# A change to a kernel

A Trainium2 kernel in raw Bass. Each change is traced through the code before it is run; then its result is given, and at the end why.

## The inputs

From the reference program:

~~~python
kernel_name = 'mk_pixart_resid_d2_seqx_r8_7ea5da'
~~~

The reference program's inputs, by name, type and shape:

~~~text
x: float32 [2, 512, 128]
cond_1024: float32 [2, 128]
ctx_1024: float32 [2, 77, 128]
mask_BxS_bf0: bool [2, 512]
mask_BxS2_bf0: bool [2, 77]
L0_xcond_attn1_wq: float32 [128, 1024]
L0_xcond_attn1_wk: float32 [128, 1024]
L0_xcond_attn1_wv: float32 [128, 1024]
L0_xcond_attn1_wo: float32 [1024, 128]
L0_xcond_attn1_bo: float32 [128]
L0_xcond_attn2_wq: float32 [128, 1024]
L0_xcond_attn2_wk: float32 [128, 1024]
L0_xcond_attn2_wv: float32 [128, 1024]
L0_xcond_attn2_wo: float32 [1024, 128]
L0_xcond_attn2_bo: float32 [128]
L0_xcond_ff_w1: float32 [128, 1024]
L0_xcond_ff_b1: float32 [1024]
L0_xcond_ff_w2: float32 [512, 128]
L0_xcond_ff_b2: float32 [128]
L0_xcond_norm1_w: float32 [128, 256]
L0_xcond_norm1_b: float32 [256]
L0_xcond_norm2_w: float32 [128, 256]
L0_xcond_norm2_b: float32 [256]
L0_xcond_norm3_w: float32 [128, 256]
L0_xcond_norm3_b: float32 [256]
L0_ffn_positions: int32 [128]
L0_ffn_theta: float32 [32]
L0_ffn_gamma1: float32 [128]
L0_ffn_gamma2: float32 [128]
L0_ffn_q_w: float32 [128, 1024]
L0_ffn_q_b: float32 [1024]
L0_ffn_k_w: float32 [128, 1024]
L0_ffn_k_b: float32 [1024]
L0_ffn_v_w: float32 [128, 1024]
L0_ffn_v_b: float32 [1024]
L0_ffn_o_w: float32 [1024, 128]
L0_ffn_o_b: float32 [128]
L0_ffn_router_w: float32 [128, 31]
L0_ffn_router_b: float32 [31]
L0_ffn_sh_w1: float32 [128, 128]
L0_ffn_sh_b1: float32 [128]
L0_ffn_sh_w2: float32 [128, 128]
L0_ffn_sh_b2: float32 [128]
L0_ffn_re_w1: float32 [31, 128, 128]
L0_ffn_re_b1: float32 [31, 128]
L0_ffn_re_w2: float32 [31, 128, 128]
L0_ffn_re_b2: float32 [31, 128]
L1_xcond_n1_w: float32 [6, 256, 128]
L1_xcond_n1_b: float32 [6, 256]
L1_xcond_n2_w: float32 [6, 256, 128]
L1_xcond_n2_b: float32 [6, 256]
L1_xcond_n3_w: float32 [6, 256, 128]
L1_xcond_n3_b: float32 [6, 256]
L1_xcond_qkv_w: float32 [6, 384, 128]
L1_xcond_so_w: float32 [6, 128, 128]
L1_xcond_cq_w: float32 [6, 128, 128]
L1_xcond_ck_w: float32 [6, 128, 128]
L1_xcond_cv_w: float32 [6, 128, 128]
L1_xcond_co_w: float32 [6, 128, 128]
L1_xcond_f1_w: float32 [6, 512, 128]
L1_xcond_f1_b: float32 [6, 512]
L1_xcond_f2_w: float32 [6, 128, 512]
L1_xcond_f2_b: float32 [6, 128]
L1_ffn_gate_w: float32 [64, 128]
L1_ffn_gate_bias: float32 [64]
L1_ffn_We_gate: float32 [64, 128, 64]
L1_ffn_We_up: float32 [64, 128, 64]
L1_ffn_We_down: float32 [64, 64, 128]
L1_ffn_Ws_gate: float32 [128, 64]
L1_ffn_Ws_up: float32 [128, 64]
L1_ffn_Ws_down: float32 [64, 128]
~~~

## The kernel

This version passes the check below. Parts that the changes do not touch are left out, as marked.

~~~python
from contextlib import ExitStack
import numpy as np
import concourse.bass as bass
from concourse import mybir
ALU = mybir.AluOpType
ACT = mybir.ActivationFunctionType
AX = mybir.AxisListType
F32 = mybir.dt.float32
BF16 = mybir.dt.bfloat16
I32 = mybir.dt.int32
U8 = mybir.dt.uint8
P = 128
B = 2
S = 512
TB = S // P
# ... lines 16 to 22 left out
EPS = 1e-5
# ... lines 24 to 36 left out
class Chain:
    def __init__(self, eng, sem):
        self.eng, self.sem, self.base, self.n = eng, sem, 0, 0
    def step(self, ins):
        ins.then_inc(self.sem, 1)
        self.n += 1
        return ins
    def after(self, ins):
        self.step(ins)
        self.eng.wait_ge(self.sem, self.base + self.n)
# ... lines 47 to 53 left out
def rstd_steps(c, dve, m, n, rms):
    seed_steps(c, dve, m, n, rms)
    y, t, u = m.rs[:, 0:n], m.lnt[:, 0:n], m.lnu[:, 0:n]
    v = m.lnv[:, 0:n]
    for _ in range(3):
        c.after(dve.tensor_tensor(t, y, y, ALU.mult))
        c.after(dve.scalar_tensor_tensor(u, t, -0.5, v, ALU.mult, ALU.mult))
        c.after(dve.scalar_tensor_tensor(y, u, 1.5, y, ALU.add, ALU.mult))
def seed_steps(c, dve, m, n, rms):
    v, y, t = m.lnv[:, 0:n], m.rs[:, 0:n], m.lnt[:, 0:n]
    mean, var = m.mv[:, 0:n, 0], m.mv[:, 0:n, 1]
    if rms:
        c.after(dve.tensor_tensor(t, mean, mean, ALU.mult))
        c.after(dve.scalar_tensor_tensor(v, t, EPS, var, ALU.add, ALU.add))
    else:
        c.after(dve.tensor_scalar(v, var, EPS, None, ALU.add))
    c.after(dve.tensor_scalar(t.bitcast(I32), v.bitcast(I32), 1, None, ALU.arith_shift_right))
    c.after(dve.tensor_scalar(y.bitcast(I32), t.bitcast(I32), -1.0, float(RSQRT_MAGIC), ALU.mult, ALU.add))
def newton_steps(c, eng, m, n):
    v, y, t, u = m.lnv[:, 0:n], m.rs[:, 0:n], m.lnt[:, 0:n], m.lnu[:, 0:n]
# ... lines 74 to 78 left out
def norm_steps(c, dve, m, src, dst, n, rms=False, row=None, apart=None):
# ... lines 80 to 82 left out
        ins = dve.bn_stats(m.st[:, t, :], src(t))
# ... lines 84 to 86 left out
    for t in range(n):
        ins = dve.bn_aggr(m.mv[:, t, :], m.st[:, t, :])
        c.after(ins) if t == n - 1 else c.step(ins)
    rstd_steps(c, dve, m, n, rms)
    for t in range(n):
        if rms:
            ins = dve.scalar_tensor_tensor(dst(t), src(t), m.rs[:, t:t + 1], row, ALU.mult, ALU.mult)
        else:
            ins = dve.tensor_scalar(dst(t), src(t), m.mv[:, t, 0:1], m.rs[:, t:t + 1], ALU.subtract, ALU.mult)
# ... lines 96 to 102 left out
def build(nc, a, debug=None):
    ctx = ExitStack()
    with ctx:
        def sb(name, shape, dt=F32):
            return ctx.enter_context(nc.sbuf_tensor(name, shape, dt))
        taken = []
        def sem(name):
            taken.append(nc.alloc_semaphore(name=name))
            return taken[-1]
# ... lines 112 to 116 left out
        m.sb, m.sem = sb, sem
# ... lines 118 to 122 left out
        m.mv = sb("mv", [P, T, 2])
        m.lnv = sb("lnv", [P, T])
        m.lnt = sb("lnt", [P, T])
        m.lnu = sb("lnu", [P, T])
        m.rs = sb("rs", [P, T])
# ... lines 128 to 137 left out
        m.pair = sb("pair", [P, 4 * S])
# ... lines 139 to 163 left out
def finish(nc, a, m):
    stored = m.sem("stored")
# ... lines 166 to 170 left out
def set_affine(c, dve, m, normb, first, count):
    emb = m.ps[:, 7, 0:4 * count].rearrange("p (k s b) -> p k s b", s=2, b=B)
    aff = m.aff[:, first:first + count]
    for b in range(B):
        c.after(dve.tensor_tensor(aff[:, :, :, b], emb[:, :, :, b], normb[:, first:first + count, :], ALU.add))
    c.after(dve.tensor_scalar(aff[:, :, 0, :], aff[:, :, 0, :], 1.0, None, ALU.add))
def embed(pe, m, normw, count, done):
    emb = m.ps[:, 7, 0:4 * count].rearrange("p (k b) -> p k b", b=B)
    for k in range(2 * count):
        last = pe.matmul(emb[:, k, :], lhsT=normw[:, k * P:(k + 1) * P], rhs=m.condT[:], start=True, stop=True)
    last.then_inc(done, 1)
class Opening:
    def __init__(self, m, a, loads):
        self.m, self.a, self.loads = m, a, loads
        self.tables_loaded, self.x_loaded, self.cond_loaded, self.rows_loaded, self.ctx_loaded, self.ident_set, \
            self.ident_made, self.emb_done, self.order, self.aff_ready, self.reduced, self.zeroed, \
            self.masked, self.row_order = \
            (m.sem("start_" + s) for s in ("tables_loaded", "x_loaded", "cond_loaded", "rows_loaded", "ctx_loaded",
# ... lines 189 to 216 left out
        for one in (m.ident, m.identb):
# ... lines 218 to 299 left out
def norm_block(nc, m, name, k=None, first=None, add_row=None, rms_row=None, to_y=False,
               first_only=False, loads=None, later=None):
    order = m.sem(name + "_order")
    xn_ready, turned, hT_ready = m.sem(name + "_xn"), m.sem(name + "_turned"), m.sem(name + "_hT")
    emb_done, tables = m.sem(name + "_emb"), m.sem(name + "_tables")
# ... lines 305 to 350 left out
class Norm:
    def __init__(self, m, name, b, k=None, rms_row=None, add_row=None, src=None, dst=None):
        self.m, self.b, self.k, self.rms_row, self.add_row = m, b, k, rms_row, add_row
        self.src, self.dst = m.y if src is None else src, m.xn if dst is None else dst
        self.order, self.xn_ready, self.turned, self.hT_ready = \
            (m.sem(f"{name}_{s}") for s in ("order", "xn_ready", "turned", "hT_ready"))
    def begin(self, dve):
        self.c = Chain(dve, self.order)
    def stats(self, dve):
# ... lines 360 to 363 left out
        for t in range(TB):
            ins = dve.bn_aggr(m.mv[:, t, :], m.st[:, t, :])
            c.after(ins) if t == TB - 1 else c.step(ins)
    def root(self, dve, part):
# ... lines 368 to 370 left out
        else:
            y, t, u, v = m.rs[:, 0:TB], m.lnt[:, 0:TB], m.lnu[:, 0:TB], m.lnv[:, 0:TB]
# ... lines 373 to 375 left out
    def apply(self, dve):
        m, b, c = self.m, self.b, self.c
        for t in range(TB):
            k = b * TB + t
            if self.rms_row is not None:
                ins = dve.scalar_tensor_tensor(self.dst[:, k, :], self.src[:, k, :], m.rs[:, t:t + 1], m.rows[:, self.rms_row, :],
                                               ALU.mult, ALU.mult)
            else:
                ins = dve.tensor_scalar(self.dst[:, k, :], self.src[:, k, :], m.mv[:, t, 0:1], m.rs[:, t:t + 1],
# ... lines 385 to 402 left out
def self_attention_block(nc, m, name, w, w_loaded, rope=None, bias=None, tail=None, opening=None):
    causal = rope is not None
    sem = lambda s: m.sem(f"{name}_{s}")
    raw_ready, cos_done, sin_done, q_ready, k_ready = \
        (sem(s) for s in ("raw_ready", "cos_done", "sin_done", "q_ready", "k_ready"))
    swapped = [sem("q_swapped"), sem("k_swapped")]
    s_done, max_done, exp_done, inverted, p_ready = \
        (sem(s) for s in ("s_done", "max_done", "exp_done", "inverted", "p_ready"))
    pv_done, cT_ready = sem("pv_done"), sem("cT_ready")
    ring = Mem()
    ring.filled = {bank: sem(f"filled{bank}") for bank in (4, 5, 7)}
    ring.emptied = {bank: sem(f"emptied{bank}") for bank in (4, 5, 7)}
# ... lines 415 to 438 left out
    with nc.sbuf_tensor(name + "_q", [P, 3, S], F32) as qT, \
# ... lines 440 to 478 left out
        def _(pe):
# ... lines 480 to 491 left out
            def project(n, what):
                if n not in begun:
                    begun.append(n)
                    for (first, _), loaded in zip(W_PARTS, w_loaded):
# ... lines 496 to 735 left out
def cross_attention_block(nc, m, name, w, w_loaded, head, tail):
    sem = lambda s: m.sem(f"{name}_{s}")
    kp_done, vp_done, zeroed, k_ready, v_ready = \
        (sem(s) for s in ("kp_done", "vp_done", "zeroed", "k_ready", "v_ready"))
    s_done, nm_ready, shifted, exp_done, weigh_order, p_ready = \
        (sem(s) for s in ("s_done", "nm_ready", "shifted", "exp_done", "weigh_order", "p_ready"))
    p_turned, pT_ready, pv_done, cT_ready = (sem(s) for s in ("p_turned", "pT_ready", "pv_done", "cT_ready"))
    RING = (4, 5, 6, 7)
    filled = {bank: sem(f"filled{bank}") for bank in RING}
    emptied = {bank: sem(f"emptied{bank}") for bank in RING}
# ... lines 746 to 969 left out
def load_pairs(sp, w, source, w_loaded):
    for (p0, p1), loaded in zip(W_PARTS, w_loaded):
        sp.dma_start(w[:, p0:p1, :], source[:, p0:p1, :]).then_inc(loaded, 16)
def stage_a(nc, a, m):
    w1_loaded = [m.sem(f"A1_w_loaded{i}") for i in range(3)]
    w2_loaded = [m.sem(f"A2_w_loaded{i}") for i in range(3)]
    later_loaded = m.sem("later_loaded")
    C4 = 4
    sem = lambda s: m.sem("A3_" + s)
    loaded, g_done, a_done, gelu_done, u_ready, f_done, y_added = \
        (sem(s) for s in ("loaded", "g_done", "a_done", "gelu_done", "u_ready", "f_done", "y_added"))
    norm2 = [Norm(m, f"A2n{b}", b, k=1, add_row=R_BO2) for b in range(B)]
    norm3 = [Norm(m, f"A3n{b}", b, k=2, add_row=R_FB2) for b in range(B)]
    with nc.sbuf_tensor("A3_w1", [P, 8 * P], F32) as w1, nc.sbuf_tensor("A3_b1", [P, 8], F32) as b1, \
# ... lines 984 to 997 left out
        feed_forward_a(nc, m, w1, b1, w2, loaded, g_done, a_done, gelu_done, u_ready, f_done, y_added, later_loaded,
# ... lines 999 to 1020 left out
def feed_forward_a(nc, m, w1, b1, w2, loaded, g_done, a_done, gelu_done, u_ready, f_done, y_added, later_loaded,
                   head):
    C4 = 4
    with nc.sbuf_tensor("A3_g", [P, 2, S], F32) as g, nc.sbuf_tensor("A3_u", [P, B, C4, S], F32) as u, \
# ... lines 1025 to 1066 left out
        def _(dve):
# ... lines 1068 to 1082 left out
            c = Chain(dve, y_added)
# ... lines 1084 to 1089 left out
def stage_b(nc, a, m, e):
    w_loaded = m.sem("B_w_loaded")
    wa_loaded = [m.sem(f"B1_w_loaded{i}") for i in range(3)]
# ... lines 1093 to 1108 left out
class Router(Norm):
    def __init__(self, m, name, e, small, b):
        super().__init__(m, name, b, rms_row=R_G2)
        self.e = e
        self.logits_done, self.l_ready, self.e_done, self.gates_ready, self.g_turned, self.gT_ready = \
            (m.sem(f"{name}_{s}") for s in ("logits_done", "l_ready", "e_done", "gates_ready", "g_turned", "gT_ready"))
        at = 0
# ... lines 1116 to 1215 left out
QUAD = 4
QUADS = H // QUAD
VW = P // QUAD
# ... lines 1219 to 1282 left out
VECTOR = (
    {"MAX": [594, 603, 648, 662, 670, 679, 687, 714, 722, 730, 739, 783, 792, 805, 820, 834, 846, 859, 867,
# ... lines 1285 to 1291 left out
     "SEED2": [1811],
# ... lines 1293 to 1299 left out
     "SEED3": [2534],
     "FEED_BACK": [2715],
     "STATS1": [305],
     "SEED1": [325],
# ... lines 1304 to 1311 left out
    {"MAX": [289, 297, 308, 316, 324, 332, 342, 350, 364, 372, 380, 388, 406, 414, 422, 440, 452, 460, 471,
# ... lines 1313 to 1319 left out
     "SEED2": [1590],
# ... lines 1321 to 1327 left out
     "SEED3": [2232],
     "FEED_BACK": [2414],
     "STATS1": [0],
     "SEED1": [26],
# ... lines 1332 to 1374 left out
     "GELU": [2318, 2340, 2348, 2356],
     "NORM1": [97],
     "PART_Q": [181],
     "V": [205],
     "PART_K": [193],
     "PART_Q2": [229],
     "PART_K2": [217]},
)
GPSIMD = (
    {"VX": [1856],
     "BIAS": [2573],
     "ADD_K": [474],
     "REST_K": [494],
     "LAST_K": [515]},
    {"VX": [1635],
     "BIAS": [2277],
     "ADD_K": [167],
     "REST_K": [200],
     "LAST_K": [224]},
)
SYNC = (
    {"STACK_MAX": [872, 1098, 1331, 1534],
     "PART_Q": [459],
     "PART_K": [495],
     "PART_Q2": [477],
     "LAST_Q": [489],
     "PART_K2": [515],
     "LAST_K": [529]},
    {"STACK_MAX": [484, 669, 982, 1160],
     "PART_Q": [188],
     "PART_K": [206],
     "PART_Q2": [236],
     "LAST_Q": [254],
# ... lines 1408 to 1413 stand in the diff
ROWS_STACKED = 6 * B * 16
def hits(slots, s):
    return [i for i, x in enumerate(slots) if x == s]
def last_reader(n, i):
    at = TENSOR[n % B]
    if i == 0:
        slots = [(at["Q"][k], ("q", n, k)) for k in range(2)] + [(at["K"][k], ("k", n, k)) for k in range(2)]
        return max(slots + [(at["V"][0], ("v", n))])[1]
    if i == 1:
        return max((at["CQ"][k], ("cq", n, k)) for k in range(2))[1]
    return max((at["FEED"][k], ("ff", n, k)) for k in range(4))[1]
def timeline(tables):
    return sorted({(n * WINDOW + s, n, s) for n in range(UNITS) for slots in tables[n % B].values() for s in slots})
def fixed(n):
    return 2 if n < UNITS - 1 else 1
def turns_aside(n, t):
    return n % B == 1 and t % 2 == 1 and n < UNITS - 1
D_STRIDE = 30
D_EXPERTS = 300
STEPS_D = PAIR_D + 1
ROUTE_PARTS = 12
def experts_plan():
    last = [(UNITS - B + b) * WINDOW + VECTOR[b]["FEED_BACK"][0] for b in range(B)]
    plan = {"PE": [], "ACT": [], "DVE": []}
    begin = 0
    for b in range(B):
        at = last[b]
        plan["DVE"].append((at + 6, "norm", b, 0))
        plan["PE"].append((at + 66, "turn_norm", b, 0))
        plan["ACT"].append((at + 76, "copy_norm", b, 0))
        plan["PE"].append((at + 84, "logits", b, 0))
        plan["ACT"].append((at + 94, "sigmoid", b, 0))
        for i in range(ROUTE_PARTS):
            plan["DVE"].append((at + 104 + 14 * i, "route", b, i))
# ... lines 1448 to 1465 left out
B_LAST = VECTOR[0]["STATS1"][0] - FIRST_NORM
# ... lines 1467 to 1474 left out
    step = lambda k: B_FIRST + k * B_STRIDE
# ... lines 1476 to 1485 left out
        at = B_FIRST + min(k, E_MOE) * B_STRIDE + max(k - E_MOE, 0) * B_STRIDE_1
# ... lines 1487 to 1494 left out
    at = B_END + WX_LOAD
# ... lines 1496 to 1505 left out
def router_memory(flat, first, small, prob):
# ... lines 1507 to 1514 left out
    at = 2 * E_D
# ... lines 1516 to 1520 left out
    d.st, d.mv = some(6), some(2)
    d.lnv, d.lnt, d.lnu, d.rs = (some(1)[:, :, 0] for _ in range(4))
    d.ws = first[:, 0:3 * P].rearrange("p (k d) -> p k d", d=P)
    return d
def norms(n, i):
    if i:
        return 2 + 3 * n + i - (n == UNITS - 1)
    return n + 1 if n < 2 else 2 + 3 * (n - 1)
def stage_c(nc, a, m, e_b):
    with ExitStack() as held:
        def sb(name, shape, dt=F32):
            return held.enter_context(nc.sbuf_tensor("C_" + name, shape, dt))
# ... lines 1533 to 1539 left out
        w = sb("w", [P, 2, LW])
        attn = sb("attn", [P, B, 3 * 4 * S])
        qs = attn[:, :, 0:4 * S].bitcast(BF16).rearrange("p b (h s) -> p b h s", s=S)
        ks = attn[:, :, 4 * S:8 * S].bitcast(BF16).rearrange("p b (h s) -> p b h s", s=S)
        va = attn[:, :, 8 * S:12 * S].rearrange("p b (t h w) -> p b t h w", t=TB, h=H)
        ew = attn[:].rearrange("p b (e k d) -> p (b e) k d", k=3, d=P)
        cos, sin = sb("cos", [P, S]), sb("sin", [P, S])
        first = sb("first", [P, 9 * S])
        rot = first[:, 0:4 * S].rearrange("p (i k s) -> p i k s", i=2, k=2)
        full = first[:, 4 * S:6 * S].rearrange("p (i s) -> p i s", i=2)
        parts = first[:, 6 * S:9 * S].bitcast(BF16).rearrange("p (i k s) -> p i k s", i=2, k=3)
        rem = rot[:, :, 0, :]
        vx = sb("vx", [CTX, B, H, VW])
        valid = sb("valid", [P, B, TB])
        mk = sb("mk", [P, B, TB], U8)
        mrow, mrowc = sb("mrow", [1, B, S], U8), sb("mrowc", [P, B, CTX], U8)
        krow, ones_row = sb("krow", [3, B, S], BF16), sb("ones_row", [1, S], BF16)
        krowc, onesc = sb("krowc", [P, B, 4, CTX], BF16), sb("onesc", [P, P], BF16)
        nm, nmp = sb("nm", [P, 2, TB, 2, 2]), sb("nmp", [P, 2, TB, 8], BF16)
        nmT = sb("nmT", [8, 2, S], BF16)
        nmx, nmpx = sb("nmx", [P, TB, H]), sb("nmpx", [P, TB, 4, 2, H], BF16)
        nmTx = sb("nmTx", [P, S], BF16)
        prob = m.big[:, 0:8 * S].rearrange("p (i j k s) -> p i j k s", i=2, j=2, k=2)
        d = router_memory(first, cos, sin, prob)
        eg, emid, eh = (prob[:, i // 2, i % 2, :, :] for i in range(3))
        eacc = prob[:, 1, 1, 0, :]
        flat = m.big[:, 8 * S:16 * S]
        shared = flat.rearrange("p (a s) -> p a s", s=S)
        u = shared[:, 0:4, :]
        BC = B * CTX
        WX = LAYERS * 3 * P
        wx = flat[:, 0:WX].rearrange("p (l c) -> p l c", c=3 * P)
        rotc = flat[:, WX:WX + 2 * BC].rearrange("p (r s) -> p r s", r=2)
        fullc = flat[:, WX + 2 * BC:WX + 3 * BC]
        probx = shared[0:CTX, :, :].rearrange("p (r g) s -> p r g s", r=2)
        cw, cwx = (m.pair[:, i * 2 * S:(i + 1) * 2 * S].rearrange("p (k s) -> p k s", s=S) for i in range(2))
        rden = sb("rden", [P, TB * QUAD])
        cn = m.cn[:].rearrange("p (b t d) -> p b t d", b=B, d=P)
        cT = sb("cT", [P, S])
        qx = sb("qx", [P, S])
        rotx = m.hT
        hT = sb("hT", [P, S])
        ps = m.ps
        SCALE = 1.0 / float(np.sqrt(np.float32(HD)))
        S_BANK, ST_BANK, PV_BANK, RING = 0, 2, 4, (5, 6, 7)
        (const_loaded, consts_made, consts_set, rows_ready, rows_stacked, w_loaded0, w_loaded1, filled0, filled1,
         filled2, filled3, filled4, filled5, filled6, filled7, emptied0, emptied1, emptied2, emptied3, emptied4,
         emptied5, emptied6, emptied7,
         nm_ready, max_stacked, pv_done, cw_ready,
         order, xn_ready, qx_ready, nmx_ready, expx_done, vx_ready,
         q_sum, k_sum, parts_q, parts_k, q_rem, k_rem, q_p3, k_p3, stacked, va_ready,
         bias_added, seeded, cross_loaded, kc_ready, sel_made) = \
            (m.sem("C_" + n) for n in
             ("const_loaded", "consts_made", "consts_set", "rows_ready", "rows_stacked", "w_loaded0", "w_loaded1",
              "filled0", "filled1", "filled2", "filled3", "filled4", "filled5", "filled6", "filled7", "emptied0", "emptied1", "emptied2",
              "emptied3", "emptied4", "emptied5", "emptied6", "emptied7", "nm_ready", "max_stacked", "pv_done", "cw_ready", "order", "xn_ready",
              "qx_ready", "nmx_ready", "expx_done", "vx_ready", "q_sum", "k_sum",
              "parts_q", "parts_k", "q_rem", "k_rem", "q_p3", "k_p3", "stacked", "va_ready",
              "bias_added", "seeded", "cross_loaded", "kc_ready",
              "sel_made"))
        w_loaded = (w_loaded0, w_loaded1)
        (d_small, d_w_loaded0, d_w_loaded1, dn_ready, d_order, w_ready, gT_ready, sel_set, dsel_made, gate_done, up_done,
         wb_done, silu_done, mid_done, h_ready, down_done, acc_ready) = \
            (m.sem("D_" + n) for n in
# ... lines 1604 to 1610 stand in the diff
        rows_d = lambda e: P if e else F_D
        FIRST_DONE = UNITS * 16 * 2 * len(COMBOS)
        filled = {0: filled0, 1: filled1, 2: filled2, 3: filled3, 4: filled4, 5: filled5, 6: filled6, 7: filled7}
        emptied = {0: emptied0, 1: emptied1, 2: emptied2, 3: emptied3, 4: emptied4, 5: emptied5, 6: emptied6, 7: emptied7}
        place = {}
        def arrived(eng, key):
            bank, use = place[key]
            eng.wait_ge(filled[bank], use)
            return bank
        def drained(eng, key):
            bank, use = place[key]
            eng.wait_ge(emptied[bank], use)
        layer = lambda n: n // B
        weight = lambda n, col: w[:, layer(n) % 2, col:col + P]
        side = lambda hp, rows: slice(HALF * hp, HALF * hp + rows)
        up_bank = lambda k: k % 2 if k < E_MOE else ST_BANK
        down_bank = lambda k: ST_BANK + 1 + k % 2
        def tile_of(i):
            q, k = divmod(i, 8)
            return q, k // 4, k % 4
        def tile_T_of(j):
            q, k = divmod(j, 8)
            return q, k // 2, k % 2
        with nc.Block() as block:
            @block.tensor
            def _(pe):
                uses, turns = dict.fromkeys(filled, 0), []
                def take(key, bank):
                    uses[bank] += 1
                    place[key] = bank, uses[bank]
                    if uses[bank] > 1:
                        pe.wait_ge(emptied[bank], uses[bank] - 1)
                    return bank
# ... lines 1644 to 1673 left out
                def weigh(n, g):
# ... lines 1675 to 1687 left out
                    for ct in range(QUAD):
                        last = pe.matmul(ps[ct * VW:(ct + 1) * VW, PV_BANK, :], lhsT=va[:, b, kt, q * QUAD + ct, :],
# ... lines 1690 to 1718 left out
                def turn_norm(key, b, count):
                    pe.wait_ge(xn_ready, count)
# ... lines 1721 to 1808 left out
                def weigh_x(c, q):
# ... lines 1810 to 1812 left out
                    for ct in range(QUAD):
                        last = pe.matmul(ps[ct * VW:(ct + 1) * VW, bank, :], lhsT=vx[:, c % B, q * QUAD + ct, :],
# ... lines 1815 to 1830 left out
                def step(n, s):
                    b, at = n % B, TENSOR[n % B]
                    if s in at["NORM1"]:
                        turn_norm(("hT1", n), b, norms(n, 0))
# ... lines 1835 to 1861 left out
                    if s in at["NORM2"]:
                        turn_norm(("hT2", n), b, norms(n, 1))
# ... lines 1864 to 1879 left out
                    if s in at["NORM3"]:
                        turn_norm(("hT3", n), b, norms(n, 2))
# ... lines 1882 to 1986 left out
            def _(sp):
# ... lines 1988 to 2000 left out
                def step(n, s):
                    at = SYNC[n % B]
                    if s in at["PART_Q"]:
                        if n % B and n > B and layer(n) + 1 < LAYERS:
                            drained(sp, ("f2", n - B))
                            load(layer(n) + 1)
                        sp.wait_ge(parts_q, 2 * n + 1)
                        stack(n, 0, 0)
                    if s in at["PART_K"]:
                        sp.wait_ge(parts_k, 2 * n + 1)
                        stack(n, 1, 0)
                    if s in at["PART_Q2"]:
                        sp.wait_ge(parts_q, 2 * n + 2)
                        stack(n, 0, 1)
                    if s in at["LAST_Q"]:
                        sp.wait_ge(q_p3, n + 1)
                        stack(n, 0, 2)
                    if s in at["PART_K2"]:
                        sp.wait_ge(parts_k, 2 * n + 2)
                        stack(n, 1, 1)
                    if s in at["LAST_K"]:
                        sp.wait_ge(k_p3, n + 1)
                        stack(n, 1, 2)
                    for q in hits(at["STACK_MAX"], s):
                        stack_max(n, q)
# ... lines 2026 to 2030 left out
                sp.dma_start(mrowc[:], a["maskc_rows"].rearrange("(o b) s -> o b s", o=1).broadcast_to([P, B, CTX]))\
                    .then_inc(const_loaded, 16)
                sp.dma_start(mkc[:], a["maskc_cols"]).then_inc(const_loaded, 16)
                sp.dma_start(cross.cos[:], a["C_cosx"]).then_inc(cross_loaded, 16)
                sp.dma_start(cross.sin[:], a["C_sinx"]).then_inc(cross_loaded, 16)
                sp.dma_start(slot[:], a["C_slot"]).then_inc(cross_loaded, 16)
                load(1)
                sp.wait_ge(consts_set, CONSTS)
                sp.wait_ge(rows_ready, 1)
                every = lambda x, r: x.rearrange("r (k s) -> r k s", k=1).broadcast_to([r, H // 2, S])
                for b in range(B):
                    for hp in range(2):
                        r0 = HALF * hp + MASK_ROW
                        sp.dma_start(qs[r0:r0 + 1, b, :, :], every(ones_row[:], 1)).then_inc(rows_stacked, 16)
                        sp.dma_start(ks[r0:r0 + 1, b, :, :], every(krow[0:1, b, :], 1)).then_inc(rows_stacked, 16)
                        r0 = HALF * hp + MAX_ROW
                        sp.dma_start(ks[r0:r0 + 2, b, :, :], every(krow[1:3, b, :], 2)).then_inc(rows_stacked, 16)
                moved = False
                for at, n, s in timeline(SYNC):
                    if at >= B_END and not moved:
                        moved = True
                        arrived(sp, ("down_b", B * E_MOE - 1))
                        arrived(sp, ("down_b", B * E_MOE - 2))
                        sp.dma_start(wx, a["C_wx"]).then_inc(cross_loaded, 16)
                    step(n, s)
                sp.wait_ge(stacked, FIRST_DONE)
                sp.dma_start(d.ws, a["D_ws"]).then_inc(d_small, 16)
                sp.dma_start(d.gw, a["D_gw"]).then_inc(d_small, 16)
                sp.dma_start(d.gb, a["D_gb"].rearrange("(o e) -> o e", o=1).broadcast_to([P, E_D])).then_inc(d_small, 16)
                for b in range(B):
                    sp.wait_ge(pv_done, (UNITS - B + b + 1) * 16)
                    for i in range(2):
                        part = slice((2 * b + i) * PAIR_D // 4, (2 * b + i + 1) * PAIR_D // 4)
                        sp.dma_start(ew[:, part, :, :], a["D_ew"][part].rearrange("e p k d -> p e k d"))\
                            .then_inc(d_w_loaded[b], 16)
            @block.gpsimd
            def _(pool):
                pool.memset(krow[:], 1.0).then_inc(consts_set, 1)
                pool.memset(ones_row[:], 1.0).then_inc(consts_set, 1)
                pool.memset(onesc[:], 1.0).then_inc(consts_set, 1)
                for one in (nmpx, vx):
                    pool.memset(one[:], 0.0).then_inc(consts_set, 1)
# ... lines 2073 to 2078 stand in the diff
                        pool.tensor_tensor(full[:, 1, :], rot[:, 1, 0, :], rot[:, 1, 1, :], ALU.add).then_inc(k_sum, 1)
                    if s in at["REST_K"]:
                        pool.wait_ge(parts_k, 2 * n + 1)
                        pool.tensor_tensor(rem[:, 1, :], full[:, 1, :], parts[:, 1, 0, :], ALU.subtract)\
                            .then_inc(k_rem, 1)
                    if s in at["LAST_K"]:
                        pool.wait_ge(parts_k, 2 * n + 2)
                        pool.tensor_tensor(parts[:, 1, 2, :], rem[:, 1, :], parts[:, 1, 1, :], ALU.subtract)\
                            .then_inc(k_p3, 1)
                    if s in at["VX"]:
                        pool.wait_ge(xn_ready, norms(n, 1))
                        for k in range(2):
                            drained(pool, ("vx", b, k))
                        pool.tensor_copy(vx[:, b, :, 0:HD], cross.v[:, b, layer(n), :].rearrange("p (h d) -> p h d", d=HD))\
                            .then_inc(vx_ready, 1)
                    if s in at["BIAS"]:
                        pool.wait_ge(xn_ready, norms(n, 2))
                        y = m.y[:, b * TB:(b + 1) * TB, :]
                        row = R_F2B + layer(n)
                        pool.tensor_tensor(y, y, m.rows[:, row:row + 1, :].broadcast_to([P, TB, P]), ALU.add)\
                            .then_inc(bias_added, 1)
                for b in range(B):
                    pool.memset(attn[:, b, 0:8 * S], 0.0).then_inc(consts_set, 1)
                def spread_heads():
                    pool.memset(cross.sel[:], 0.0).then_inc(sel_made, 1)
                    for part in range(8):
                        pool.wait_ge(sel_made, part + 1)
                        pool.affine_select(out=cross.sel[:], in_=cross.sel[:], compare_op=ALU.not_equal, fill=1.0,
                                           base=-H * part, pattern=[[-1, H], [0, CTX]], channel_multiplier=1)\
                            .then_inc(sel_made, 1)
                def spread_gates():
                    pool.wait_ge(stacked, FIRST_DONE)
                    pool.memset(d.sel, 0.0).then_inc(sel_set, 1)
# ... lines 2112 to 2119 left out
                for _, n, s in timeline(GPSIMD):
                    if n == UNITS - 1 and s in GPSIMD[n % B]["VX"]:
                        spread_gates()
                    step(n, s)
                    if n == 0 and s in GPSIMD[n % B]["LAST_K"]:
# ... lines 2125 to 2248 left out
                        if b == 0:
                            act.wait_ge(stacked, FIRST_DONE)
                        bank = arrived(act, ("dn", b))
                        act.activation(d.hT[:, b, :], ps[:, bank, :], ACT.Copy).then_inc(emptied[bank], 1)
                    elif name == "sigmoid":
                        if b:
                            act.wait_ge(w_ready, b)
                        bank = arrived(act, ("dl", b))
                        act.activation(d.scores, ps[:, bank, 0:TB * E_D].rearrange("p (t e) -> p t e", e=E_D),
                                       ACT.Sigmoid).then_inc(emptied[bank], 1)
                    else:
                        k = b * STEPS_D + e
                        r = rows_d(e)
                        act.wait_ge(gate_done, k + 1)
                        if k >= 2:
                            act.wait_ge(mid_done, k - 1)
                        else:
                            act.wait_ge(pv_done, UNITS * 16)
                        act.activation(eg[0:r, k % 2, :], ps[0:r, GATE_BANK, :], ACT.Silu).then_inc(silu_done, 1)
                for late, what in merged(SCALAR, early_plan["ACT"] + plan["ACT"]):
                    if late:
                        apart(*what)
                    else:
                        step(*what)
            @block.vector
            def _(dve):
                c_ = Chain(dve, order)
                tiles = lambda n: m.y[:, n % B * TB:(n % B + 1) * TB, :]
                def stats(n, count):
                    if count > 1:
                        dve.wait_ge(xn_ready, count - 1)
                    for t in range(TB):
                        ins = dve.bn_stats(m.st[:, t, :], m.y[:, n % B * TB + t, :])
# ... lines 2282 to 2291 stand in the diff
                                                ALU.subtract, ALU.mult)
                        if t < TB - 1:
                            c_.step(ins)
                    ins.then_inc(xn_ready, 1)
                def row_max(n, i, hp):
                    q, pq, t = tile_of(i)
                    bank = arrived(dve, ("s", n, i, hp))
                    dve.tensor_reduce(nm[:, q % 2, t, pq, hp:hp + 1], ps[:, bank, :], AX.X, ALU.max,
                                      negate=True).then_inc(emptied[bank], 1)
                def split_max(n, q):
                    drained(dve, ("s", n, 8 * q + 7, 1))
                    if n or q >= 2:
                        k = n * QUADS + q - 2
                        arrived(dve, ("nmT", k // QUADS, k % QUADS))
                    two = nmp[:, q % 2, :, :].rearrange("p t (h w k) -> p w t h k", h=2, w=2)
                    source = nm[:, q % 2, :, :, :].rearrange("p t k h -> p t h k")
                    c_.after(dve.tensor_copy(two[:, 0], source))
                    dve.tensor_tensor(two[:, 1], source, two[:, 0], ALU.subtract).then_inc(nm_ready, 1)
                normalised = []
                def normalise(key, n, q):
                    for last in normalised[-1:]:
                        drained(dve, last)
                    normalised.append(key)
                    bank = arrived(dve, key)
                    by_head = ps[:, bank, :].rearrange("p (t j d) -> p t j d", t=TB, j=QUAD)
                    inv = rden[:].rearrange("p (t j) -> p t j", t=TB)
                    c_.after(dve.reciprocal(inv, by_head[:, :, :, HD]))
                    dve.tensor_tensor(cn[:, n % B, :, q * QUAD * HD:(q + 1) * QUAD * HD]
                                      .rearrange("p t (j d) -> p t j d", d=HD), by_head[:, :, :, 0:HD],
                                      inv.rearrange("p t (j o) -> p t j o", o=1).broadcast_to([P, TB, QUAD, HD]),
                                      ALU.mult).then_inc(emptied[bank], 1)
                def add_out(c, k):
                    bank = arrived(dve, ("out", c, k))
                    dve.tensor_tensor(tiles(c), tiles(c), ps[:, bank, :].rearrange("p (t d) -> p t d", t=TB), ALU.add)\
                        .then_inc(emptied[bank], 1)
                def step(n, s):
                    b, at = n % B, VECTOR[n % B]
                    if s in at["STATS1"]:
# ... lines 2330 to 2337 stand in the diff
                        apply(n, norms(n, 1))
                    if s in at["APPLY3"]:
                        apply(n, norms(n, 2))
                    for k in hits(at["ROTATE_Q"], s):
                        if n:
                            dve.wait_ge(parts_q, 2 * n)
                        bank = arrived(dve, ("q", n, k))
                        dve.tensor_tensor(rot[:, 0, k, :], ps[:, bank, :], (cos, sin)[k][:], ALU.mult)\
                            .then_inc(emptied[bank], 1)
                    if s in at["ADD_Q"]:
                        for r in range(2):
                            drained(dve, ("q", n, r))
                        dve.tensor_tensor(full[:, 0, :], rot[:, 0, 0, :], rot[:, 0, 1, :], ALU.add).then_inc(q_sum, 1)
                    for k in hits(at["ROTATE_K"], s):
                        if n:
                            dve.wait_ge(k_p3, n)
                        bank = arrived(dve, ("k", n, k))
                        dve.tensor_tensor(rot[:, 1, k, :], ps[:, bank, :], (cos, sin)[k][:], ALU.mult)\
                            .then_inc(emptied[bank], 1)
                    if s in at["REST_Q"]:
                        dve.wait_ge(parts_q, 2 * n + 1)
                        dve.tensor_tensor(rem[:, 0, :], full[:, 0, :], parts[:, 0, 0, :], ALU.subtract).then_inc(q_rem, 1)
                    if s in at["LAST_Q"]:
                        dve.wait_ge(parts_q, 2 * n + 2)
                        dve.tensor_tensor(parts[:, 0, 2, :], rem[:, 0, :], parts[:, 0, 1, :], ALU.subtract)\
                            .then_inc(q_p3, 1)
                    for k in hits(at["MAX"], s):
                        row_max(n, k // 2, k % 2)
                    for q in hits(at["SPLIT_MAX"], s):
                        split_max(n, q)
                    for q in hits(at["NORMALISE"], s):
                        normalise(("cw", n, q), n, q)
                    if s in at["OUT"]:
                        add_out(n, 0)
# ... lines 2372 to 2379 stand in the diff
                            .then_inc(emptied[bank], 1)
                    if s in at["ADD_X"]:
                        for r in range(2):
                            drained(dve, ("cq", n, r))
                        dve.tensor_tensor(qx[:], rotx[:, 0, :], rotx[:, 1, :], ALU.add).then_inc(qx_ready, 1)
                    for t in hits(at["MAX_X"], s):
                        for r in range(4):
                            bank = arrived(dve, ("sx", n, t, r))
                            dve.tensor_reduce(nmx[:, t, 4 * r:4 * r + 4],
                                              ps[:, bank, 0:4 * CTX].rearrange("p (j k) -> p j k", k=CTX),
                                              AX.X, ALU.max, negate=True).then_inc(emptied[bank], 1)
                    if s in at["SPLIT_MAX_X"]:
                        drained(dve, ("sx", n, TB - 1, 3))
                        if n:
                            arrived(dve, ("nmTx", n - 1))
                        four = nmx[:].rearrange("p t (o h) -> p t o h", o=1).broadcast_to([P, TB, 4, H])
                        c_.after(dve.tensor_copy(nmpx[:, :, :, 0, :], four))
                        dve.tensor_tensor(nmpx[:, :, :, 1, :], four, nmpx[:, :, :, 0, :], ALU.subtract)\
                            .then_inc(nmx_ready, 1)
                    for q in hits(at["NORMALISE_X"], s):
                        normalise(("cwx", n, q), n, q)
                    if s in at["OUT_X"]:
                        add_out(n, 1)
# ... lines 2403 to 2410 stand in the diff
                        dve.tensor_tensor(tiles(n), tiles(n), ps[:, bank, :].rearrange("p (t d) -> p t d", t=TB), ALU.add)\
                            .then_inc(emptied[bank], 1)
                def tables_k(l):
                    spread = [x[:, 0:CTX].rearrange("p (o s) -> p o s", o=1).broadcast_to([P, B, CTX])
                              for x in (cross.cos, cross.sin)]
                    both = lambda x: x.rearrange("p (b s) -> p b s", b=B)
                    for r in range(2):
                        bank = arrived(dve, ("kx", l, r))
                        dve.tensor_tensor(both(rotc[:, r, :]), both(ps[:, bank, 0:BC]), spread[r], ALU.mult)\
                            .then_inc(emptied[bank], 1)
                    for r in range(2):
                        drained(dve, ("kx", l, r))
                    c_.after(dve.tensor_tensor(fullc, rotc[:, 0, :], rotc[:, 1, :], ALU.add))
                    for j in range(4):
                        dve.tensor_scalar(cross.k[:, B * l:B * l + B, j, :], both(fullc), slot[:, j:j + 1], None,
                                          ALU.mult).then_inc(kc_ready, 1)
                cd = Chain(dve, d_order)
                GE = E_D // G_D
                TAKEN = -2.0e30
                per_group = lambda x: x.rearrange("p t (g o) -> p t g o", o=1).broadcast_to([P, TB, G_D, GE])
                by_group = lambda x: x.rearrange("p t (g e) -> p t g e", e=GE)
                top = d.top.rearrange("p t (g k) -> p t g k", k=8)
                def route(b, i):
                    if i == 0:
                        cd.step(dve.memset(d.gs, NEG))
                        drained(dve, ("dl", b))
                        if b == 0:
                            dve.wait_ge(d_small, 48)
                        cd.after(dve.tensor_tensor(d.sc, d.scores, d.gb.rearrange("p (o e) -> p o e", o=1)
                                                   .broadcast_to([P, TB, E_D]), ALU.add))
                    elif i <= TB:
                        for g in range(G_D):
                            cd.step(dve.max(top[:, i - 1, g, :], d.sc[:, i - 1, g * GE:(g + 1) * GE]))
# ... lines 2444 to 2492 left out
                def expert(k):
# ... lines 2494 to 2497 left out
                    for t in range(TB):
                        y = m.y[:, b * TB + t, :]
                        if e and t < TB - 1:
                            dve.wait_ge(y_added, (k - 1) * (TB - 1) + t + 1)
                        dve.scalar_tensor_tensor(y, ps[:, bank, t * P:(t + 1) * P], e_b.gates[:, b * TB + t, e:e + 1], y,
                                                 ALU.mult, ALU.add).then_inc(y_added if t < TB - 1 else emptied[bank], 1)
                def first_norm(b, part):
                    if part == 0:
                        drained(dve, ("down_b", (b + 1) * E_MOE - 1))
                        dve.wait_ge(y_added, (b + 1) * E_MOE * (TB - 1))
                        x = m.x[:, b * TB:(b + 1) * TB, :]
                        c_.after(dve.tensor_tensor(x, x, tiles(b), ALU.add))
                        for t in range(TB):
                            ins = dve.bn_stats(m.st[:, t, :], m.x[:, b * TB + t, :])
                            c_.after(ins) if t == TB - 1 else c_.step(ins)
                        for t in range(TB):
                            ins = dve.bn_aggr(m.mv[:, t, :], m.st[:, t, :])
                            c_.after(ins) if t == TB - 1 else c_.step(ins)
                    elif part == 1:
                        rstd_steps(c_, dve, m, TB, False)
                    else:
                        for t in range(TB):
                            k = b * TB + t
                            ins = dve.tensor_scalar(m.y[:, k, :], m.x[:, k, :], m.mv[:, t, 0:1], m.rs[:, t:t + 1],
                                                    ALU.subtract, ALU.mult)
                            c_.after(ins) if t == TB - 1 else c_.step(ins)
                def consts(i):
                    if i == 0:
                        dve.wait_ge(consts_set, CONSTS_SMALL)
                        dve.wait_ge(const_loaded, 96)
                        c_.step(dve.tensor_scalar(cross.validc[:], mkc[:], -1.0, 1.0, ALU.mult, ALU.add))
                        c_.step(dve.tensor_scalar(cross.bias[:], mkc[:], NEG, None, ALU.mult))
                        c_.after(dve.tensor_scalar(krow[0:1], mrow[:], NEG, None, ALU.mult))
                        dve.sem_inc(rows_ready, 1)
                    elif i == 1:
                        for j in range(4):
                            c_.step(dve.tensor_scalar(krowc[:, :, j, :], mrowc[:], NEG, None, ALU.mult))
                        c_.after(dve.tensor_scalar(valid[:], mk[:], -1.0, 1.0, ALU.mult, ALU.add))
                    else:
# ... lines 2537 to 2539 left out
                        c_.step(ins)
                        if t == TB - 1:
                            c_.after(dve.tensor_copy(vx[:, b, :, HD:HD + 1], cross.validc[:, b:b + 1]
# ... lines 2543 to 2545 left out
                def apart(name, b, e):
                    x = m.x[:, b % B * TB:(b % B + 1) * TB, :]
                    if name == "residual":
                        c_.after(dve.tensor_tensor(tiles(b), tiles(b), m.xn[:, b * TB:(b + 1) * TB, :], ALU.add))
# ... lines 2550 to 2621 left out
                for late, what in merged(VECTOR, early_plan["DVE"] + plan["DVE"]):
# ... lines 2623 to 2712 left out
~~~

## The check

Each version is built for the chip and then run in the instruction-level simulator with its race detector on. The run must end, and the outputs must be finite and agree with the reference within bounds. A version can fail by a data race, a semaphore race, a deadlock, NaN or inf, wrong values, a read of memory that it has not written, or a refusal by the build. The simulator fills memory that was never written with NaN and refuses most reads of bytes that still belong to an earlier tile.

## Change 1, to the kernel above

~~~diff
--- before.py
+++ after.py
@@ -1408,6 +1408,9 @@
      "PART_K2": [224],
      "LAST_K": [248]},
 )
+for places, of in zip(GPSIMD, VECTOR):
+    for i in "123":
+        places["ROOT" + i] = of.pop("SEED" + i)
 CONSTS_SMALL = 6
 CONSTS = CONSTS_SMALL + 2
 CONSTS_MADE = 1
@@ -1604,7 +1607,7 @@
              ("small", "w_loaded0", "w_loaded1", "dn_ready", "order", "w_ready", "gT_ready", "sel_set", "sel_made",
               "gate_done", "up_done", "wb_done", "silu_done", "mid_done", "h_ready", "down_done", "acc_ready"))
         d_w_loaded = (d_w_loaded0, d_w_loaded1)
-        y_added = m.sem("C_y_added")
+        y_added, spread_known, rooted = m.sem("C_y_added"), m.sem("C_spread_known"), m.sem("C_rooted")
         rt = Router(m, "C_router", e_b, first, 1)
         plan, early_plan = experts_plan(), first_plan()
         GATE_BANK, UP_BANK, WB_BANK, DOWN_BANK = 2, 3, PV_BANK, 1
@@ -2073,6 +2076,11 @@
                 pool.memset(attn[:, :, 8 * S:12 * S], 0.0).then_inc(consts_set, 1)
                 def step(n, s):
                     b, at = n % B, GPSIMD[n % B]
+                    for i in range(3):
+                        if s in at[("ROOT1", "ROOT2", "ROOT3")[i]]:
+                            pool.wait_ge(spread_known, norms(n, i))
+                            pool.tensor_scalar(m.rs[:, 0:TB], m.mv[:, 0:TB, 1], EPS, -0.5, ALU.add, ALU.pow)\
+                                .then_inc(rooted, 1)
                     if s in at["ADD_K"]:
                         for r in range(2):
                             drained(pool, ("k", n, r))
@@ -2282,10 +2290,11 @@
                         c_.after(ins) if t == TB - 1 else c_.step(ins)
                     for t in range(TB):
                         ins = dve.bn_aggr(m.mv[:, t, :], m.st[:, t, :])
-                        c_.after(ins) if t == TB - 1 else c_.step(ins)
-                def seed():
-                    rstd_steps(c_, dve, m, TB, False)
+                        if t < TB - 1:
+                            c_.step(ins)
+                    ins.then_inc(spread_known, 1)
                 def apply(n, count):
+                    dve.wait_ge(rooted, count)
                     for t in range(TB):
                         k = n % B * TB + t
                         ins = dve.tensor_scalar(m.xn[:, k, :], m.y[:, k, :], m.mv[:, t, 0:1], m.rs[:, t:t + 1],
@@ -2330,8 +2339,6 @@
                         if n >= B:
                             drained(dve, ("f2", n - B))
                         stats(n, norms(n, 0))
-                    if s in at["SEED1"]:
-                        seed()
                     if s in at["APPLY1"]:
                         apply(n, norms(n, 0))
                     if s in at["APPLY2"]:
@@ -2372,8 +2379,6 @@
                     if s in at["STATS2"]:
                         drained(dve, ("out", n, 0))
                         stats(n, norms(n, 1))
-                    if s in at["SEED2"]:
-                        seed()
                     for k in hits(at["ROTATE_X"], s):
                         bank = arrived(dve, ("cq", n, k))
                         dve.tensor_tensor(rotx[:, k, :], ps[:, bank, :], (cross.cos, cross.sin)[k][:], ALU.mult)\
@@ -2403,8 +2408,6 @@
                     if s in at["STATS3"]:
                         drained(dve, ("out", n, 1))
                         stats(n, norms(n, 2))
-                    if s in at["SEED3"]:
-                        seed()
                     if s in at["FEED_BACK"]:
                         dve.wait_ge(bias_added, n + 1)
                         bank = arrived(dve, ("f2", n))
~~~

### Trace

1. The diff, hunk by hunk.
 - Tables: `SEED1..3` are popped from each `VECTOR` dict and become `ROOT1..3` in the matching `GPSIMD` dict.
 - Semaphores: `spread_known` and `rooted` join `y_added`.
 - GpSimd `step`: three possible roots. Each waits on `spread_known`, reads `m.mv[:, 0:TB, 1]`, writes `m.rs[:, 0:TB]` and increments `rooted`.
 - DVE `stats`: the last `bn_aggr` increments `spread_known` instead of passing through `c_.after`. `seed()` is gone.
 - DVE `apply`: it first waits `rooted >= count`.
 - Three hunks remove the `SEED1`, `SEED2` and `SEED3` calls.

2. Tables. Do both dicts of the pair carry all three keys? `SEED1`, `SEED2`, `SEED3` are printed in both VECTOR dicts (325, 1811, 2534 and 26, 1590, 2232), so the pops succeed. `at[("ROOT1", "ROOT2", "ROOT3")[i]]` exists in both GPSIMD dicts. `timeline(GPSIMD)` runs over `tables[n % B].values()`, so the new slots are visited. The printed plan code reads only `STATS1` and `FEED_BACK` from VECTOR. Any use of `SEED` or `seed()` in left-out lines cannot be read.

3. Do the counts match the order of the increments? `spread_known` rises by one per `stats`.
 - First trips: `norms(0,0)=1`, `norms(1,0)=2`, `norms(0,1)=3`, `norms(0,2)=4`.
 - Middle: `norms(2,0)=2+3=5`, `norms(1,1)=2+3+1=6`, `norms(1,2)=7`, `norms(3,0)=8`, `norms(2,1)=9`.
 - Last, with U units: `norms(U-2,2)=3U-2`, `norms(U-1,1)=2+3(U-1)+1-1=3U-1`, `norms(U-1,2)=3U`.
 Every integer appears once.

 Slot order has to agree. Unit 2's `STATS1` at 2W+305 must follow unit 0's `FEED_BACK` at 2715, since it drains `("f2", 0)`. It must also precede unit 1's second norm near W+1590. These put W between about 1205 and 1265. Roots then fall at 325, W+26, 1811, 2534, 2W+325, W+1590, W+2232, which is the order 1, 2, 3, 4, 5, 6, 7. GpSimd never meets a larger count ahead of a smaller one.

4. Does one `spread_known` increment cover all four `bn_aggr` results? The first three have `c_.step` only, and the fourth carries `spread_known`. The PSUM page of the Trainium skill describes the VectorE queue as strict FIFO, with engine-attached updates firing on completion. The DVE page adds that the next op, where it is held, starts only after the pipe empties, though that is explicitly no visibility fence for a following read on the same engine. The reader here is another engine, waiting on the fourth instruction's completion; the three earlier writers finished ahead of it in the FIFO. `apply` publishes four tiles to TensorE through one `xn_ready` in the same form. No early read is found.

5. Does `apply` lose its ordering against `m.mv` and `m.rs`? The removed waits are those in `rstd_steps` and the `c_.after` on the last aggregate. For count 1: aggregate completes, `spread_known`=1, the root runs, `rooted`=1, then `dve.wait_ge(rooted, 1)`. That chain includes the DVE aggregate's own completion, so the same-engine scalar-pointer reads of `m.mv[:, t, 0:1]` are covered. `m.rs` is covered by the root's completion increment.

6. Write after read on the shared tiles. The next `stats` begins with `dve.wait_ge(xn_ready, count - 1)`. For count 2 that means apply 1 has finished, and apply 1 had waited `rooted >= 1`, so GpSimd's read of `m.mv` is over before `bn_aggr` rewrites it. Root 2 rewrites `m.rs` only after `spread_known`=2, which lies after `xn_ready`=1 and hence after apply 1's reads. The same chain holds for counts 6 and 3U.

7. `first_norm` also uses `m.mv`, `m.rs` and `m.st`, on DVE. Could it collide with a root? When it precedes `stats`, its parts end in `c_.after`, and `spread_known` comes later in the DVE stream. When it follows an `apply`, that apply has waited `rooted`, so the root's read and write are done. A place between `stats` and `apply` would have destroyed the statistics even in the earlier version; `B_LAST = VECTOR[0]["STATS1"][0] - FIRST_NORM` ties the early norm to the time before unit 0's statistics. The merged order itself is left out. The early router's DVE lines are left out too.

8. Semaphore races. Can increment k+1 of `spread_known` satisfy wait k? It needs stats k+1, behind `xn_ready >= k`, behind apply k, behind `rooted >= k`, which the root gives only after its own wait. So no. `rooted` k+1 needs `spread_known` k+1, which DVE raises after apply k's wait. Each has a single incrementing engine.

9. `c_` arithmetic. The last aggregate is neither stepped nor attached to `order`, so `n` and the semaphore both advance by three for the aggregates. Later `c_.after` targets remain reachable.

10. Could GpSimd block a root behind something that needs that root? Its neighbours are:
 - Root 1 at 325 precedes `ADD_K` at 474.
 - Root 3 at 1811 precedes `VX` at 1856, which waits `xn_ready >= 3`.
 - Root 4 at 2534 precedes `BIAS` at 2573, which waits `xn_ready >= 4`.
 - For odd units: 26 before 167, 1590 before 1635, 2232 before 2277.
 Each consumer follows its root. Before root 1 stand only the constant memsets, which show no wait. `spread_heads` sits after `LAST_K` of unit 0 at 515 and waits only on its own `sel_made`. `spread_gates` waits `stacked` at `FIRST_DONE`; it sits just before the last unit's `VX`, after that unit's second root. Stacking depends on first norms, all rooted earlier. No cycle appears.

11. Operands. Both tiles are SBUF fp32, so the rule that GpSimd cannot touch PSUM is respected. Input is [128, 4] with a step of two elements, output [128, 4], two immediates. `ALU.add` with EPS then `ALU.pow` with -0.5 gives (var+EPS)^-0.5, the quantity the seed and three Newton steps approximated. Variance is non-negative, so the base is at least 1e-5 and no NaN arises. The Trainium skill does not say whether `pow` is accepted on GpSimd; that stays a risk. The mean is still read by `apply` from column 0.

12. Space. No tensor is added. Two semaphores are added; the full total cannot be formed from the printed lines.

13. Weighing. No race, cycle or wrong value follows from the printed lines. The riskiest new access is GpSimd's write of `m.rs` and read of `m.mv` across engines, closed by `pool.wait_ge(spread_known, norms(n, i))` and `dve.wait_ge(rooted, count)` together with `dve.wait_ge(xn_ready, count - 1)`. What remains is acceptance of `pow`, the semaphore budget and left-out uses of the removed names. The forecast is a pass.

Verdict before the run: it passes the check (chance of passing: 82 in 100).

### Result

The version was refused by the build.

~~~text
AssertionError: tensor_scalar on nc.gpsimd: op0=add and op1=pow must each be one of bypass, add, subtract, mult, max, min, is_equal, is_gt, is_ge, is_le, is_lt, the Pool engine's TENSOR_SCALAR op set (neuron-cc: NCC_IXCG966 "Instruction engine check failed (Pool)"; a bit-vector op pair is a Vector-engine-only form there, NCC_IBIR766). not_equal and the bit-vector ops run on nc.vector.tensor_scalar; divide, pow, mod and abs_max on neither engine's tensor_scalar
  line 161, in build: stage_c(nc, a, m, e)
  line 2069, in stage_c: @block.gpsimd
  line 2131, in _: step(n, s)
  line 2082, in step: pool.tensor_scalar(m.rs[:, 0:TB], m.mv[:, 0:TB, 1], EPS, -0.5, ALU.add, ALU.pow)\
~~~

## Trying a fix

The message names `op0=add and op1=pow` in `tensor_scalar` on `nc.gpsimd`: Pool's set holds add, subtract, mult, max, min and comparisons, and neither engine's `tensor_scalar` takes pow. The added root line set it off; step 11 had left this acceptance as a risk. Moving the instruction to `dve` would therefore be refused too. A repair needs the root from accepted operations. The old seed shifts bits with `ALU.arith_shift_right`, also outside Pool's set, while its Newton iterations need only multiplies and an add. So `stats` runs `seed_steps` on the Vector engine before raising `spread_known`, and GpSimd iterates at the ROOT slots. Each iteration becomes four dependent instructions, three iterations twelve, chained on `rooted`; hence `apply` must wait for `12 * count`. No other printed line uses `ALU.pow`.

~~~diff
--- before.py
+++ after.py
@@ -2075,4 +2075,5 @@
                     pool.memset(one[:], 0.0).then_inc(consts_set, 1)
                 pool.memset(attn[:, :, 8 * S:12 * S], 0.0).then_inc(consts_set, 1)
+                cr = Chain(pool, rooted)
                 def step(n, s):
                     b, at = n % B, GPSIMD[n % B]
@@ -2080,6 +2081,10 @@
                         if s in at[("ROOT1", "ROOT2", "ROOT3")[i]]:
                             pool.wait_ge(spread_known, norms(n, i))
-                            pool.tensor_scalar(m.rs[:, 0:TB], m.mv[:, 0:TB, 1], EPS, -0.5, ALU.add, ALU.pow)\
-                                .then_inc(rooted, 1)
+                            v, y, t, u = m.lnv[:, 0:TB], m.rs[:, 0:TB], m.lnt[:, 0:TB], m.lnu[:, 0:TB]
+                            for _ in range(3):
+                                cr.after(pool.tensor_tensor(t, y, y, ALU.mult))
+                                cr.after(pool.tensor_tensor(t, t, v, ALU.mult))
+                                cr.after(pool.tensor_scalar(u, t, -0.5, 1.5, ALU.mult, ALU.add))
+                                cr.after(pool.tensor_tensor(y, y, u, ALU.mult))
                     if s in at["ADD_K"]:
                         for r in range(2):
@@ -2291,9 +2296,9 @@
                     for t in range(TB):
                         ins = dve.bn_aggr(m.mv[:, t, :], m.st[:, t, :])
-                        if t < TB - 1:
-                            c_.step(ins)
-                    ins.then_inc(spread_known, 1)
+                        c_.after(ins) if t == TB - 1 else c_.step(ins)
+                    seed_steps(c_, dve, m, TB, False)
+                    dve.sem_inc(spread_known, 1)
                 def apply(n, count):
-                    dve.wait_ge(rooted, count)
+                    dve.wait_ge(rooted, 12 * count)
                     for t in range(TB):
                         k = n % B * TB + t
~~~

GpSimd now uses only mult and add on fp32 tiles, so the refusal should go. Each Newton instruction waits for its predecessor; `dve.sem_inc` follows the completed seed, as with `rows_ready`. The next `stats` waits on `xn_ready`, so the shared `m.lnv`, `m.lnt`, `m.lnu` and `m.rs` are free. No tensor or further semaphore is added. The new risks are the twelvefold count, the Vector block that the refused build had not reached, and left-out users of these tiles. A pass is likely. Chance of passing: 83 in 100.

The patched version passed the check.

The run confirms that the arithmetic moved to accepted operations and that waits for `12 * count` fit the chain; the patched version was not run on a chip. The patch cures the fault for the check. It gives up part of the move: the three `seed_steps` instructions return to the Vector engine, now inside `stats`. GpSimd keeps the iterations. No run was made without the waits between the instructions of an iteration, so the pass does not show that each of them is needed.

## Why change 1 failed

The rule is the build's: each operation of a `tensor_scalar` has to be in the set of the engine that issues it, and the message gives that set. Before the change, these lines were protected because the root was made on the Vector engine from a bitcast shift, multiplies and adds, with no power operation at all.

On a chip. The build refuses this version, so no program exists and nothing reaches a chip.

The trace in hindsight. Step 11 went wrong. It checked memory space, shape, immediates and arithmetic, but left the acceptance of `pow` on GpSimd open as a risk. Step 13 listed that acceptance as remaining, yet called the cross-engine access on `m.rs` and `m.mv` the riskiest, and the forecast was a pass at 82.

The printed code gave a warning. The kernel took the reciprocal root with `seed_steps`, an integer shift and a multiply-add on bitcast data, followed by three rounds of `tensor_tensor` and `scalar_tensor_tensor` in `rstd_steps`. No printed `tensor_scalar` on either engine used `ALU.pow`, and the printed Pool arithmetic used only `ALU.add` and `ALU.subtract`. One instruction replacing all of that made the operation itself the thing to settle.

The counts of step 3 recount correctly, and the patched version still relies on them: it scales the wait on `rooted` by twelve and leaves the wait on `spread_known` as it was.

To carry over. When a change adds a `tensor_scalar` or moves one to another engine, check each of `op0` and `op1` against the op set that the issuing engine takes for that instruction, apart from operand memory and shape; `ALU.pow` is refused in the `tensor_scalar` of the Pool engine and of the Vector engine alike.
